# A change to a kernel

A Trainium2 kernel in raw Bass. Each change is traced through the code before it is run; then its result is given, and at the end why.

## The inputs

From the reference program:

~~~python
kernel_name = 'mk_adaln_attn_ffn_d1_seqx_r8_65ba74'
~~~

The reference program's inputs, by name, type and shape:

~~~text
x: float32 [4, 256, 256]
fside_BxSxS_0: float32 [4, 256, 256]
cond_512: float32 [4, 64]
L0_cond_w: float32 [256]
L0_cond_u: float32 [256]
L0_attn_Wq: float32 [256, 2048]
L0_attn_Wk: float32 [256, 512]
L0_attn_Wv: float32 [256, 512]
L0_attn_Wg: float32 [2048, 4]
L0_attn_Wd: float32 [512, 4]
L0_attn_Wo: float32 [2048, 256]
L0_cond2_w: float32 [256]
L0_cond2_u: float32 [256]
L0_ffn_gate_weight: float32 [64, 256]
L0_ffn_gate_up_weights: float32 [64, 256, 192]
L0_ffn_down_weights: float32 [64, 96, 256]
~~~

## The kernel

This version passes the check below. Parts that the changes do not touch are left out, as marked.

~~~python
from contextlib import ExitStack
import numpy as np
import concourse.bass as bass
from concourse import mybir
ALU = mybir.AluOpType
ACT = mybir.ActivationFunctionType
AX = mybir.AxisListType
F32 = mybir.dt.float32
F32R = mybir.dt.float32r
# ... lines 10 to 17 stand in the diff
EXP_CAP = 30.0
SIG_CAP = 88.0
BANK = 512
def adaln_attn_ffn(nc, x_t, side_t, cond, wu_t, wq_l, wk_l, wv_l, wq_t, wv_t, wgd_l, wo_l, gw_t, experts, out):
    _, NB, CC, T = side_t.shape
    C = CC * P
    NT = NB * T
    NTB = NT // P
    TB = T // P
    HD = P
    H = wq_l.shape[2] // HD
    KV = wk_l.shape[2] // HD
    G = H // KV
    NE = gw_t.shape[2]
    EW = experts.shape[2]
    I2 = (EW - C) // CC
    I = I2 // 2
    TD = cond.shape[1]
    TOPK = 8
    SCALE = float(HD) ** -0.5
    NU = NB * KV
# ... lines 39 to 59 stand in the diff
            return ctx.enter_context(nc.semaphore(name))
        ps = ctx.enter_context(nc.psum_tensor("ps", [P, 8, BANK], F32))
        o = 0
        def take(n):
            nonlocal o
            r = o
            o += n
            return r
        xT = at("xT", [P, CC, NT], take(8 * KIB))
# ... lines 69 to 81 stand in the diff
        dfac = tiny("dfac", [P, NB])
        ofac = tiny("ofac", [P, NB])
        wu = tiny("wu", [P, 8])
        edec = tiny("edec", [P, 2, 2])
# ... lines 86 to 92 left out
        ge = tiny("ge", [P, TB, KV])
        gs = tiny("gs", [P, TB, KV])
        gb = tiny("gb", [P, TB, KV])
# ... lines 96 to 106 stand in the diff
        eukv = at("eukv", [P, CC, T], take(2 * KIB))
        nf = at("nf", [P, CC, T], take(2 * KIB))
# ... lines 109 to 133 stand in the diff
        bm0 = [at(f"bm0_{i}", [P, KV, P], r2 + 8 * KIB + 2 * KIB * i) for i in range(2)]
        kh = at("kh", [P, KV, T], k0, F32R)
        kl = at("kl", [P, KV, T], k0 + 4 * KIB, F32R)
# ... lines 137 to 153 left out
        zero = at("zero", [P, RW], rows_off[0])
        rows = [at(f"rows{i}", [P, TOPK, RW], off) for i, off in enumerate(rows_off + [r3])]
        assert TOPK * RW * 4 <= 12 * KIB
        h0 = r1 + 6 * KIB
# ... lines 158 to 161 left out
        ones = at("ones", [P, P], h0 + 2 * KIB + 3072)
        ktop = at("ktop", [P, NTB, TOPK], h0 + 2 * KIB + 3584)
        before = at("before", [P, 3, NE], row_off)
        e_base = at("e_base", [P, NE], row_off + 768)
        pair_slot = at("pair_slot", [P, NTB, TOPK], row_off + 1024, U32)
        rtop = at("rtop", [P, TB, TOPK], row_off + 1280)
        rmx = at("rmx", [P, TB], row_off + 1344)
# ... lines 169 to 198 stand in the diff
            sem(n) for n in ("ld_cond", "ld_wu", "ld_gw", "ld_wk", "ld_wv", "ld_wq", "ld_wo"))
        ident_ready = sem("ident_ready")
# ... lines 201 to 208 left out
        dve_seq = sem("dve_seq")
# ... lines 210 to 224 left out
        scores, logits, exps, recips, norms = (sem(n) for n in ("scores", "logits", "exps", "recips", "norms"))
        pt_done, pt_copied = sem("pt_done"), sem("pt_copied")
        ot_done, ot_copied = sem("ot_done"), sem("ot_copied")
        out_done, x_added = sem("out_done"), sem("x_added")
        zeroed = sem("zeroed")
        sig2_ready, h2_full = sem("sig2_ready"), sem("h2_full")
        rt_logits, rt_shift, rt_exp, rt_pick, rt_comb = (
            sem(n) for n in ("rt_logits", "rt_shift", "rt_exp", "rt_pick", "rt_comb"))
        tri_zero, consts_ready, pad_set, ids_set = sem("tri_zero"), sem("consts_ready"), sem("pad_set"), sem("ids_set")
        h2_turned, x2_turned, rows_x, x2_copied = (sem(n) for n in ("h2_turned", "x2_turned", "rows_x", "x2_copied"))
        pos_done, rows_w, counted, cols_ready, cols_turned, rows_ready = (
            sem(n) for n in ("pos_done", "rows_w", "counted", "cols_ready", "cols_turned", "rows_ready"))
        sent = [sem("sent0"), sem("sent1")]
# ... lines 238 to 245 stand in the diff
        scattered = [sem(f"scattered{i}") for i in range(NOUT)]
# ... lines 247 to 278 left out
        turn_bank = lambda t: 4 if t == NTB - 1 else 3
        sent_ahead = lambda t: 16 * TOPK * (t // 2)
# ... lines 281 to 290 stand in the diff
        def _(sp):
# ... lines 292 to 294 left out
            sp.dma_start(cond_b[:], cond.rearrange("(o b) d -> o (b d)", o=1).to_broadcast([P, NB * TD])).then_inc(ld_cond, 16)
# ... lines 296 to 301 left out
            sp.dma_start(wk[:], wk_l).then_inc(ld_wk, 16)
            sp.dma_start(wv[:], wv_l).then_inc(ld_wv, 16)
# ... lines 304 to 308 left out
            for b in range(NB):
# ... lines 310 to 323 left out
                    sp.wait_ge(wq_lo, KV - 1 + b)
# ... lines 325 to 373 stand in the diff
            for i in range(2):
                sp.wait_ge(y_copied, i + 1)
                sp.dma_start(out_t[:, HB + 2 * i:HB + 2 * i + 2], pairs[0][:, HB + 2 * i:HB + 2 * i + 2]).then_inc(stored, 16)
            sp.wait_ge(stored, 48)
        @block.gpsimd
        def _(pool):
            nc.gpsimd.memset(ident[:], 0.0).then_inc(ident_ready, 1)
# ... lines 381 to 387 stand in the diff
            def cond_products(job):
# ... lines 389 to 391 left out
                nc.gpsimd.tensor_tensor(eukv[:], euk[:], vT[:, :, b * T:(b + 1) * T], ALU.mult).then_inc(cond_uv, 1)
            def cond_sums(job):
# ... lines 394 to 396 left out
                nc.gpsimd.tensor_tensor(df[:], df[:], euk[:], ALU.add).then_inc(cond_sum, 1)
                nc.gpsimd.tensor_tensor(nf[:], nf[:], eukv[:], ALU.add).then_inc(cond_sum, 1)
            def masks(b):
                pool.wait_ge(bm_loaded[b % 2], 32 * (b // 2 + 1))
                for m in (bm0[b % 2][:], bm1[b % 2][:, :, P:T]):
                    nc.gpsimd.affine_select(out=m, in_=m, compare_op=ALU.is_ge, fill=BIG, base=0,
                                            pattern=[[0, KV], [-1, P]], channel_multiplier=1).then_inc(bm_ready, 1)
# ... lines 404 to 445 left out
            for u in range(NU):
# ... lines 447 to 459 left out
                if u == KV:
                    pool.wait_ge(x_added, 1)
                    nc.gpsimd.memset(tri[:], 0.0).then_inc(tri_zero, 1)
                    pool.wait_ge(tri_zero, 1)
                    nc.gpsimd.affine_select(out=tri[:], in_=tri[:], compare_op=ALU.is_ge, fill=1.0, base=0,
# ... lines 465 to 470 stand in the diff
                    for r in rows[:2]:
                        nc.gpsimd.memset(r[:, :, C:RW], 0.0).then_inc(pad_set, 1)
                    pool.wait_ge(pad_set, 2)
                for t in sent_in(u):
                    if t == TB * QUICK:
                        send_rows(t, range(TOPK // 2, TOPK))
                    else:
                        number_rows(t)
                        if t == LAST[0] - 1:
# ... lines 480 to 488 stand in the diff
                for i, t in enumerate(LAST):
                    pool.wait_ge(rows_x, t + 1)
                    pool.wait_ge(rows_w, TOPK * LAST[0] + 2 * j + i + 1)
# ... lines 492 to 507 stand in the diff
            def link(ins):
                seq[0] += 1
                ins.then_inc(act_seq, 1)
                act.wait_ge(act_seq, seq[0])
            copy = lambda o_, i_, s=1.0: nc.scalar.activation(o_, i_, ACT.Copy, scale=s)
            def proj_hi_part(j):
# ... lines 514 to 517 left out
                if kind == "Q":
                    p3 = p.rearrange("p (m t) -> p m t", m=2)
                    copy(qh[:, 2 * h:2 * h + 2, :], p3[:, :, P:T], -SCALE)
                    copy(qf[:, 2 * h:2 * h + 2, :], p3[:, :, 0:P], -SCALE).then_inc(proj_hi, 1)
# ... lines 522 to 678 left out
            route_exp(NB - 1)
# ... lines 680 to 705 stand in the diff
        @block.vector
        def _(dve):
            seq = [0]
            def link(ins):
                seq[0] += 1
                ins.then_inc(dve_seq, 1)
                dve.wait_ge(dve_seq, seq[0])
# ... lines 713 to 1000 left out
            def last_hit(m):
# ... lines 1002 to 1005 left out
                V.scalar_tensor_tensor(out=hit[:, m % TOPK, :], in0=key[:, i, :], scalar=ktop[:, n, k:k + 1], in1=rcomb[:, i, :],
                                       op0=ALU.is_equal, op1=ALU.mult, accum_out=rows[row_buf(n)][:, k, C:C + 1]).then_inc(rows_w, 1)
# ... lines 1008 to 1014 left out
            dve.wait_ge(rows_w, TOPK * LAST[0])
            dve.wait_ge(sent[LAST[0] % 2], sent_ahead(LAST[0]))
# ... lines 1017 to 1019 left out
            dve.wait_ge(pt_done, 3 * NU)
# ... lines 1021 to 1080 stand in the diff
            ins.then_inc(y_ready, 1)
        @block.tensor
        def _(pe):
# ... lines 1084 to 1087 left out
            T_ = lambda o_, i_, n=P: nc.tensor.transpose(o_, i_, ident[0:n, 0:n])
# ... lines 1089 to 1306 left out
            nc.tensor.matmul(ps[:, 0, 0:NE], ones[:], before[:, NTB % 3, :], start=True, stop=True).then_inc(counted, 1)
            for k in range(4):
                if k >= 2:
                    pe.wait_ge(x2_copied, k - 1)
# ... lines 1311 to 1356 stand in the diff
                                           start=(r < 0), stop=(r == TOPK - 1))
# ... lines 1358 to 1378 left out
def kernel(**inputs):
    import numpy as _np
# ... lines 1381 to 1387 stand in the diff
    ne, inner, width = dn.shape
    packed = _np.zeros((ne, 128, 2 * gu.shape[2] + width), dn.dtype)
# ... lines 1390 to 1402 left out
~~~

## The check

Each version is built for the chip and then run in the instruction-level simulator with its race detector on. The run must end, and the outputs must be finite and agree with the reference within bounds. A version can fail by a data race, a semaphore race, a deadlock, NaN or inf, wrong values, a read of memory that it has not written, or a refusal by the build. The simulator fills memory that was never written with NaN and refuses most reads of bytes that still belong to an earlier tile.

## Change 1, to the kernel above

~~~diff
--- before.py
+++ after.py
@@ -10,8 +10,12 @@
 U32 = mybir.dt.uint32
 I32 = mybir.dt.int32
 SP_ENGINE = mybir.EngineType.SP
+PE_ENGINE = mybir.EngineType.PE
+ACT_ENGINE = mybir.EngineType.Activation
+DVE_ENGINE = mybir.EngineType.DVE
 P = 128
 KIB = 1024
+SLAB = 219 * KIB + 512
 BIG = float(2.0 ** 100)
 FLT_MIN = float(np.finfo(np.float32).tiny)
 FLT_BIG = 3.0e38
@@ -39,21 +43,25 @@
     RW = C + 4
     CAP = NT
     HALF = NT // 2
-    MORE = (NT * TOPK - NE) // P
-    TILES = NE + MORE
-    NMORE = CAP // P - 1
-    NBUF = 16
+    R = P // 2
+    MORE = P
+    NMORE = CAP // R - 1
+    NROW = 10
+    NCOPY = 4
+    LOADS = 16
+    PER = NE // LOADS
     NOUT = 8
     NPAIR = NT * TOPK
-    assert C == 256 and T == 256 and G == 4 and MORE < P and NTB == 8 and TOPK == 8
+    assert C == 256 and T == 256 and G == 4 and NTB == 8 and TOPK == 8
+    assert NE + (NT * TOPK - NE) // R <= NE + MORE and NE % (2 * LOADS) == 0
     bias_d = nc.dram_tensor("bias_rows", [NB, KV, T], F32, kind="Internal").ap()
     empty_d = nc.dram_tensor("empty_rows", [NB, KV, T], F32, kind="Internal").ap()
     slot_d = nc.dram_tensor("slot_rows", [NE * CAP, RW], F32, kind="Internal").ap()
     pair_d = nc.dram_tensor("pair_rows", [NPAIR, C], F32, kind="Internal").ap()
     with ExitStack() as ctx:
         slab_base = [0]
-        slab = ctx.enter_context(nc.sbuf_tensor("slab", [P, 206 * KIB // 4], F32))
-        base = nc.sbuf_base - 206 * KIB
+        slab = ctx.enter_context(nc.sbuf_tensor("slab", [P, SLAB // 4], F32))
+        base = nc.sbuf_base - SLAB
         def at(name, shape, off, dt=F32):
             return nc.alloc_sbuf_tensor_at(name, shape, dt, offset=base + off)
         def sem(name):
@@ -69,13 +77,13 @@
         vT = at("vT", [P, CC, NT], take(8 * KIB))
         sig = at("sig", [P, CC, NT], take(8 * KIB))
         ident = at("ident", [P, P], take(512))
-        small = take(2 * KIB)
+        small = take(2 * KIB + 256)
         so = [small]
         def tiny(name, shape):
             n = int(np.prod(shape[1:])) * 4
             t = at(name, shape, so[0])
             so[0] += (n + 31) // 32 * 32
-            assert so[0] <= small + 2 * KIB
+            assert so[0] <= small + 2 * KIB + 256
             return t
         tfsum = tiny("tfsum", [P, NB])
         tf = tiny("tf", [P, NB])
@@ -96,11 +104,26 @@
         bneg = tiny("bneg", [P, KV, TB])
         gwT = tiny("gwT", [P, CC, NE])
         iota_p = tiny("iota_p", [P, 1])
-        iota_r = tiny("iota_r", [P, 1])
         dump_p = tiny("dump_p", [P, 1])
         tile_no = tiny("tile_no", [P, 1])
+        upper = tiny("upper", [P, 1])
+        row_in = tiny("row_in", [P, 1])
+        row_back = tiny("row_back", [P, 1])
+        i_off = tiny("i_off", [P, NMORE])
+        t_cols = tiny("t_cols", [P, 3])
         wgd_sb = tiny("wgd_sb", [P, H + KV, KV])
-        cond_off = o
+        w_off = o
+        wqh = at("wqh", [P, CC, H * HD], take(16 * KIB), F32R)
+        wql = at("wql", [P, CC, H * HD], take(16 * KIB), F32R)
+        wk = at("wk", [P, CC, KV * HD], take(4 * KIB))
+        wv = at("wv", [P, CC, KV * HD], take(4 * KIB))
+        hf = at("hf", [P, 2, CC, T], take(4 * KIB))
+        hh = at("hh", [P, 2, CC, T], take(4 * KIB), F32R)
+        hl = at("hl", [P, 2, CC, T], take(4 * KIB), F32R)
+        free_projected = (o - w_off) // (PER * EW * 4)
+        k0 = take(8 * KIB)
+        qoff = take(8 * KIB)
+        free_scored = (o - w_off) // (PER * EW * 4)
         ek = at("ek", [P, CC, T], take(2 * KIB))
         ekv = at("ekv", [P, CC, T], take(2 * KIB))
         euk = at("euk", [P, CC, T], take(2 * KIB))
@@ -109,25 +132,19 @@
         df = at("df", [P, CC, T], take(2 * KIB))
         nb_ = at("nbk", [P, CC, T + 8], take(CC * (T + 8) * 4))
         db_ = at("dbk", [P, CC, T + 8], take(CC * (T + 8) * 4))
-        hf = at("hf", [P, 2, CC, T], take(4 * KIB))
-        hh = at("hh", [P, 2, CC, T], take(4 * KIB), F32R)
-        hl = at("hl", [P, 2, CC, T], take(4 * KIB), F32R)
-        proj_base = o
-        wqh = at("wqh", [P, CC, H * HD], take(16 * KIB), F32R)
-        wql = at("wql", [P, CC, H * HD], take(16 * KIB), F32R)
-        wk = at("wk", [P, CC, KV * HD], take(4 * KIB))
-        wv = at("wv", [P, CC, KV * HD], take(4 * KIB))
-        wo_off = o
+        v01 = take(16 * KIB)
         wo_sb = at("wo_sb", [P, H, C], take(16 * KIB))
-        k0 = take(8 * KIB)
         r2 = take(20 * KIB + 128)
-        v01 = take(16 * KIB)
-        qoff = take(8 * KIB)
+        free_kept = (o - w_off) // (PER * EW * 4)
         r1 = take(16 * KIB)
+        ei_row, ei_off = (at(n, [P, NE, NMORE], take(NE * NMORE * 4)) for n in ("ei_row", "ei_off"))
+        assert o <= w_off + NE * EW * 4
+        o = w_off + NE * EW * 4
         r3 = take(16 * KIB)
         row_off = take(3 * KIB)
         rows_off = [take(TOPK * RW * 4), r2 + 12 * KIB]
-        assert o <= 206 * KIB, o / KIB
+        spare = take(5 * KIB)
+        assert o <= SLAB, o / KIB
         wT = at("wT", [P, H, C], r2)
         wvT = at("wvT", [P, KV, C], r2 + 16 * KIB)
         bm1 = [at(f"bm1_{i}", [P, KV, T], r2 + 4 * KIB * i) for i in range(2)]
@@ -169,30 +186,31 @@
         rs8 = at("rs8", [P, TB], row_off + 1376)
         ri8 = at("ri8", [P, TB], row_off + 1408)
         cond_b = at("cond_b", [P, NB * TD], k0)
-        o = cond_off
-        i_off = at("i_off", [P, NMORE], take(32))
-        ei_row, t_left, t_num, t_has, t_ord, t_row, t_one = (
-            at(n, [P, NE, NMORE], take(NE * NMORE * 4)) for n in ("ei_row", "t_left", "t_num", "t_has", "t_ord", "t_row", "t_one"))
-        assert o <= proj_base
-        o = proj_base
-        wts = [at(f"wts{i}", [P, EW], take(EW * 4)) for i in range(NBUF)]
-        assert o <= wo_off
-        o = wo_off
-        xrow = [at(f"xrow{i}", [P, RW], take((RW * 4 + 31) // 32 * 32)) for i in range(NBUF)]
-        xg = [at(f"xg{i}", [P, CC, P], take(KIB)) for i in range(3)]
-        sact = [at(f"sact{i}", [P, I], take(I * 4)) for i in range(2)]
-        aact = [at(f"aact{i}", [P, I], take(I * 4)) for i in range(2)]
-        aT = [at(f"aT{i}", [P, P], take(512)) for i in range(2)]
-        eout = [at(f"eout{i}", [P, C], take(KIB)) for i in range(NOUT)]
-        t_cols = at("t_cols", [P, 2], take(32))
-        t_rows = at("t_rows", [P, P], take(512), I32)
-        valid = at("valid", [P, TILES + 1], take(512))
-        to_dump = at("to_dump", [P, TILES + 1], take(512))
-        dest = at("dest", [P, TILES + 1], take(512), U32)
-        assert o <= qoff
-        x2tm = at("x2tm", [P, NTB, C], qoff)
-        assert r1 + 5 * 8 * KIB <= 206 * KIB
-        pairs = [at(f"pairs{r}", [P, NTB, C], 8 * KIB * r if r < 3 else r1 + 8 * KIB * (r - 3)) for r in range(TOPK)]
+        t_left, t_num, t_has = (at(n, [P, NE, NMORE], off) for n, off in (
+            ("t_left", r1 + 12 * KIB), ("t_num", r1), ("t_has", h0)))
+        wts = at("wts", [P, NE * EW], w_off)
+        x2tm = at("x2tm", [P, NTB, C], 8 * KIB)
+        o = 16 * KIB
+        xg = [at(f"xg{i}", [P, 2, CC, P], take(2 * KIB)) for i in range(2)]
+        sact = at("sact", [P, 2, I], take(2 * I * 4))
+        aact = at("aact", [P, 2, I], take(2 * I * 4))
+        aT = at("aT", [P, 2, P], take(KIB))
+        valid = at("valid", [P, (NE + MORE) // 2], take(384))
+        to_dump = at("to_dump", [P, (NE + MORE) // 2], take(384))
+        dest = at("dest", [P, (NE + MORE) // 2], take(384), U32)
+        assert o <= 24 * KIB
+        o = spare
+        t_off = at("t_off", [P, 2, MORE // 2], take(512), I32)
+        t_rows = at("t_rows", [P, MORE], take(512), I32)
+        row_size = (RW * 4 + 31) // 32 * 32
+        xrow = [at(f"xrow{i}", [P, RW], take(row_size) if i < 3 else (i - 3) * row_size) for i in range(NROW)]
+        assert (NROW - 3) * row_size <= 8 * KIB
+        copy_gu = [at(f"copy_gu{i}", [P, CC * I2], r3 + i * CC * I2 * 4) for i in range(NCOPY)]
+        copy_dn = [at(f"copy_dn{i}", [P, C], r3 + NCOPY * CC * I2 * 4 + i * KIB) for i in range(NCOPY)]
+        assert o <= spare + 5 * KIB
+        eout = at("eout", [P, NOUT, C], rows_off[0])
+        eout_first = at("eout_first", [P, 3, C], r3 + 12 * KIB)
+        pairs = [at(f"pairs{r}", [P, NTB, C], w_off + 8 * KIB * r) for r in range(TOPK)]
         ld_side, ld_x = [sem(f"ld_side{b}") for b in range(NB)], sem("ld_x")
         ld_wgd, ld_wvt, ld_wtq = sem("ld_wgd"), sem("ld_wvt"), [sem(f"ld_wtq{i}") for i in range(4)]
         ld_cond, ld_wu, ld_gw, ld_wk, ld_wv, ld_wq, ld_wo = (
@@ -238,8 +256,9 @@
         last_sent = [sem(f"last_sent{j}") for j in range(TOPK)]
         cols_read = sem("cols_read")
         key_made = sem("key_made")
-        wts_ld = [sem(f"wts_ld{i}") for i in range(NBUF)]
-        rows_ld = [sem(f"rows_ld{i}") for i in range(NBUF)]
+        wts_ld = [sem(f"wts_ld{i}") for i in range(LOADS)]
+        rows_ld = [sem(f"rows_ld{i}") for i in range(NROW)]
+        gu_copied, dn_copied = sem("gu_copied"), sem("dn_copied")
         xt_done, xt_copied, gu_done, silu_done, act_ready, at_done, at_copied, dn_done, out_copied, dest_ready = (
             sem(n) for n in ("xt_done", "xt_copied", "gu_done", "silu_done", "act_ready", "at_done", "at_copied", "dn_done",
                              "out_copied", "dest_ready"))
@@ -281,10 +300,23 @@
         LAST = (NTB - 2, NTB - 1)
         row_buf = lambda t: 2 if t == NTB - 1 else t % 2
         last_bank = (2, 5)
-        pair_landing = lambda r, h: 16 * (len(range(2 * r + h, TILES, NBUF)) + 1)
-        COLS_FROM, COLS_AT = 9, 16
         HELD = NE - TOPK
-        SEQ = list(range(HELD)) + list(range(NE, TILES)) + list(range(HELD, NE))
+        FIXED, EXTRA = NE // 2, MORE // 2
+        SEQ = list(range(HELD // 2)) + list(range(FIXED, FIXED + EXTRA)) + list(range(HELD // 2, FIXED))
+        NDBL = len(SEQ)
+        pair_ld = [[wts_ld[2 * r + h] for h in range(2)] for r in range(TOPK)]
+        wts_landing = 16 * (PER // 2)
+        pair_landing = wts_landing + 16
+        GROUPS = [[d] for d in range(TOPK // 2)] + [[d, d + 1] for d in range(TOPK // 2, NDBL, 2)]
+        NG = len(GROUPS)
+        group_of = {d: g for g, ds in enumerate(GROUPS) for d in ds}
+        FIRST_EXTRA = SEQ.index(FIXED)
+        LAST_EXTRA = FIRST_EXTRA + EXTRA - 1
+        SINGLES = TOPK // 2
+        TABLE_AT = SINGLES + 1
+        AHEAD = 8
+        def out_rows(d):
+            return eout_first[:, d] if d < 3 else eout[:, d % NOUT]
         block = ctx.enter_context(nc.Block())
         HB = NTB // 2
         @block.sync
@@ -325,49 +357,69 @@
                 sp.dma_start(emp[b % 2][:].bitcast(F32), row(empty_d, P)).then_inc(em_loaded[b % 2], 16)
                 if b == 0:
                     sp.wait_ge(zeroed, 1)
-                    first_tile = slot_d.rearrange("(e r) c -> r e c", e=NE)[0:P]
-                    sp.dma_start(first_tile, zero[:].unsqueeze(1).to_broadcast([P, NE, RW])).then_inc(zeroed, 16)
-            def load_wts(t, e):
-                if t >= NBUF:
-                    sp.wait_ge(dn_done, t - NBUF + 1)
-                sp.dma_start(wts[t % NBUF][:], experts[e].rearrange("e p n -> p (e n)")).then_inc(wts_ld[t % NBUF], 16)
-            def load_rows(t, r):
-                if t >= NBUF:
-                    sp.wait_ge(act_ready, t - NBUF + 1)
-                    sp.wait_ge(dest_ready, t - NBUF + 1)
-                sp.dma_start(xrow[t % NBUF][:], slot_d[r, :]).then_inc(rows_ld[t % NBUF], 16)
+                    first_rows = slot_d.rearrange("(e r) c -> r e c", e=NE)[0:R]
+                    sp.dma_start(first_rows, zero[0:R].unsqueeze(1).to_broadcast([R, NE, RW])).then_inc(zeroed, 16)
+            def load_kept(i):
+                for e in range(i * PER, (i + 1) * PER, 2):
+                    sp.dma_start(wts[:, e * EW:(e + 2) * EW].rearrange("p (e n) -> p e n", e=2),
+                                 experts[e:e + 2].rearrange("e p n -> p e n")).then_inc(wts_ld[i], 16)
+            def load_rows(d, first):
+                if d >= NROW:
+                    sp.wait_ge(act_ready, group_of[d - NROW] + 1)
+                for h in range(2):
+                    sp.dma_start(xrow[d % NROW][h * R:(h + 1) * R], slot_d[first[h], :]).then_inc(rows_ld[d % NROW], 16)
             sp.wait_ge(proj_done, len(order))
-            for t in range(NBUF):
-                load_wts(t, slice(t, t + 1))
+            for i in range(free_projected):
+                load_kept(i)
+            sp.wait_ge(scores, 3 * NU)
+            for i in range(free_projected, free_scored):
+                load_kept(i)
+            sp.wait_ge(h2_full, NB)
+            sp.wait_ge(out_done, NB + TB)
+            for i in range(free_scored, free_scored + 2):
+                load_kept(i)
+            next_kept = free_scored + 2
             for i in range(2):
                 sp.wait_ge(sent[i], sent_ahead(LAST[i]))
-            for s, t in enumerate(SEQ):
-                if t < NE:
-                    if s >= NBUF:
-                        load_wts(s, slice(t, t + 1))
-                    if s < TOPK:
-                        sp.wait_ge(last_sent[s], 16 * len(LAST))
-                    load_rows(s, slice(t * CAP, t * CAP + P))
+            for k in range(TOPK):
+                sp.wait_ge(last_sent[k], 16 * len(LAST))
+                if k % 2 and k < TOPK - 1:
+                    load_kept(next_kept)
+                    next_kept += 1
+            sp.wait_ge(x2_turned, NTB // 2)
+            base_of = {}
+            for d in range(SINGLES, NDBL):
+                j = SEQ[d]
+                if j < FIXED:
+                    load_rows(d, [slice((2 * j + h) * CAP, (2 * j + h) * CAP + R) for h in range(2)])
                 else:
-                    if t == NE:
+                    m = j - FIXED
+                    if m == 0:
                         sp.wait_ge(rows_ready, 1)
-                    if (t - NE) % 8 == 0:
-                        n = min(8, TILES - t)
-                        _, first = nc.values_load_multi_w_load_instructions(
-                            t_rows[0:1, t - NE:t - NE + n], engines=[SP_ENGINE], min_val=0, max_val=NE * CAP - P,
+                    if m % AHEAD == 0:
+                        _, r16 = nc.values_load_multi_w_load_instructions(
+                            t_rows[0:1, 2 * m:2 * (m + AHEAD)], engines=[SP_ENGINE], min_val=0, max_val=NE * CAP - R,
                             skip_runtime_bounds_check_because="each is 0 or an expert's base plus at most its row count less one tile")
-                    r = first[(t - NE) % 8]
-                    load_wts(s, bass.ds(r // CAP, 1))
-                    load_rows(s, bass.ds(r, P))
+                        for k in range(AHEAD):
+                            base_of[m + k] = r16[2 * k:2 * k + 2]
+                    load_rows(d, [bass.ds(r, R) for r in base_of[m]])
+                if d % 2 == 1 and next_kept < LOADS:
+                    sp.wait_ge(wts_ld[next_kept - 1], wts_landing)
+                    if next_kept == free_kept:
+                        sp.wait_ge(rows_ready, 1)
+                    load_kept(next_kept)
+                    next_kept += 1
+            sp.wait_ge(dn_done, group_of[LAST_EXTRA] + 1)
             for r in range(TOPK):
-                last = TILES - TOPK + r
-                for i in range(NOUT) if r == 0 else [last % NOUT]:
-                    sp.wait_ge(scattered[i], 16 * len(range(i, last + 1, NOUT)))
+                last = NDBL - TOPK // 2 + r // 2
+                if r % 2 == 0:
+                    for i in range(NOUT) if r == 0 else [last % NOUT]:
+                        sp.wait_ge(scattered[i], 16 * len(range(i, last + 1, NOUT)))
                 k = TOPK - 1 - r
                 for h in range(2):
                     sp.dma_start(pairs[r][:, h * HB:(h + 1) * HB],
                                  pair_d[k * NT:(k + 1) * NT].rearrange("(p b) c -> p b c", p=P)[:, h * HB:(h + 1) * HB]
-                                 ).then_inc(wts_ld[2 * r + h], 16)
+                                 ).then_inc(pair_ld[r][h], 16)
             out_t = out.rearrange("b (j p) c -> p (b j) c", p=P)
             sp.wait_ge(y_ready, 1)
             sp.dma_start(out_t[:, 0:HB], x2tm[:, 0:HB]).then_inc(stored, 16)
@@ -381,7 +433,7 @@
             pool.wait_ge(ident_ready, 1)
             nc.gpsimd.affine_select(out=ident[:], in_=ident[:], compare_op=ALU.not_equal, fill=1.0, base=0,
                                     pattern=[[-1, P]], channel_multiplier=1).then_inc(ident_ready, 1)
-            for t_, b_, m_ in ((iota_p, 0, 1), (iota_r, P - 1, -1), (dump_p, NPAIR, 0), (tile_no, 1, 1)):
+            for t_, b_, m_ in ((iota_p, 0, 1), (dump_p, NPAIR, 0), (tile_no, 1, 1)):
                 nc.gpsimd.iota(t_[:], pattern=[[0, 1]], base=b_, channel_multiplier=m_, allow_small_or_imprecise_dtypes=True)
             def f32(a):
                 return a.bitcast(F32)
@@ -465,6 +517,11 @@
                                             pattern=[[-1, P]], channel_multiplier=1)
                     nc.gpsimd.memset(ones[:], 1.0)
                     nc.gpsimd.memset(before[:, 0, :], 0.0)
+                    nc.gpsimd.iota(i_off[:], pattern=[[R, NMORE]], base=R, channel_multiplier=0, allow_small_or_imprecise_dtypes=True)
+                    nc.gpsimd.iota(ei_row[:], pattern=[[CAP, NE], [R, NMORE]], base=0, channel_multiplier=0,
+                                   allow_small_or_imprecise_dtypes=True)
+                    nc.gpsimd.iota(ei_off[:], pattern=[[EW, NE], [0, NMORE]], base=0, channel_multiplier=0,
+                                   allow_small_or_imprecise_dtypes=True)
                     nc.gpsimd.iota(e_base[:], pattern=[[CAP, NE]], base=0, channel_multiplier=0,
                                    allow_small_or_imprecise_dtypes=True).then_inc(consts_ready, 1)
                     pool.wait_ge(zeroed, 17)
@@ -480,9 +537,6 @@
                             number_last_rows(LAST[1])
                         send_rows(t, range(TOPK))
             number_last_rows(LAST[0])
-            pool.wait_ge(x_added, NB)
-            nc.gpsimd.iota(i_off[:], pattern=[[P, NMORE]], base=P, channel_multiplier=0,
-                           allow_small_or_imprecise_dtypes=True).then_inc(consts_ready, 1)
             pool.wait_ge(ids_set, NTB)
             for j in range(TOPK):
                 k = TOPK - 1 - j
@@ -492,16 +546,13 @@
                     nc.gpsimd.indirect_dma_start(
                         out=slot_d, out_offset=bass.IndirectOffsetOnAxis(ap=pair_slot[:, t, k:k + 1], axis=0),
                         in_=rows[row_buf(t)][:, k, :], in_offset=None).then_inc(last_sent[j], 16)
-            nc.gpsimd.iota(ei_row[:], pattern=[[CAP, NE], [P, NMORE]], base=0, channel_multiplier=0,
-                           allow_small_or_imprecise_dtypes=True).then_inc(consts_ready, 1)
-            for t in range(TILES):
-                pool.wait_ge(out_copied, t + 1)
-                pool.wait_ge(dest_ready, t + 1)
-                if t >= NOUT:
-                    pool.wait_ge(scattered[t % NOUT], 16 * (t // NOUT))
+            for d in range(NDBL):
+                pool.wait_ge(out_copied, group_of[d] + 1)
+                if d >= NOUT:
+                    pool.wait_ge(scattered[d % NOUT], 16 * (d // NOUT))
                 nc.gpsimd.indirect_dma_start(
-                    out=pair_d, out_offset=bass.IndirectOffsetOnAxis(ap=dest[:, t:t + 1], axis=0),
-                    in_=eout[t % NOUT][:], in_offset=None, bounds_check=NPAIR - 1, oob_is_err=False).then_inc(scattered[t % NOUT], 16)
+                    out=pair_d, out_offset=bass.IndirectOffsetOnAxis(ap=dest[:, d:d + 1], axis=0),
+                    in_=out_rows(d), in_offset=None, bounds_check=NPAIR - 1, oob_is_err=False).then_inc(scattered[d % NOUT], 16)
         @block.scalar
         def _(act):
             seq = [0]
@@ -680,26 +731,78 @@
             for t in LAST:
                 fill_rows(t)
             load_table(ACT.Silu, 2)
+            def load_first_rows(d):
+                act.wait_ge(last_sent[2 * d], 16 * len(LAST))
+                act.wait_ge(last_sent[2 * d + 1], 16 * len(LAST))
+                for h in range(2):
+                    e = 2 * SEQ[d] + h
+                    nc.scalar.dma_start(xrow[d][h * R:(h + 1) * R], slot_d[e * CAP:e * CAP + R, :]).then_inc(rows_ld[d], 16)
+            def copy_turned(a):
+                n = len(GROUPS[a])
+                act.wait_ge(at_done, a + 1)
+                if a >= 1:
+                    act.wait_ge(dn_done, a)
+                copy(aT[0:I, 0:n, :], ps[0:I, 4, 0:n * P].rearrange("p (k t) -> p k t", k=n)).then_inc(at_copied, 1)
+            def silu(u):
+                n = len(GROUPS[u])
+                act.wait_ge(gu_done, u + 1)
+                if u >= 1:
+                    act.wait_ge(act_ready, u)
+                nc.scalar.activation(sact[:, 0:n, :], ps[:, 2 + u % 2, 0:n * I2].rearrange("p (k i) -> p k i", k=n)[:, :, 0:I],
+                                     ACT.Silu).then_inc(silu_done, 1)
+            def copy_out(a):
+                d, n = GROUPS[a][0], len(GROUPS[a])
+                act.wait_ge(dn_done, a + 1)
+                act.wait_ge(dest_ready, a + 1)
+                for x in GROUPS[a]:
+                    if x >= NOUT:
+                        act.wait_ge(scattered[x % NOUT], 16 * (x // NOUT))
+                if n == 1:
+                    copy(out_rows(d), ps[:, 6 + a % 2, 0:C]).then_inc(out_copied, 1)
+                else:
+                    copy(eout[:, d % NOUT:d % NOUT + n, :], ps[:, 6 + a % 2, 0:n * C].rearrange("p (k c) -> p k c", k=n)
+                         ).then_inc(out_copied, 1)
+            dn_off = {}
+            def copy_down(g):
+                for d in GROUPS[g]:
+                    m = SEQ[d] - FIXED
+                    if m < 0:
+                        continue
+                    if m == 0:
+                        act.wait_ge(rows_ready, 1)
+                        for i in range(LOADS):
+                            act.wait_ge(wts_ld[i], wts_landing)
+                        for i in range(3):
+                            act.wait_ge(scattered[i], 16)
+                    if m % AHEAD == 0:
+                        _, o8 = nc.values_load_multi_w_load_instructions(
+                            t_off[0:1, 1, m:m + AHEAD], engines=[ACT_ENGINE], min_val=0, max_val=(NE - 1) * EW,
+                            skip_runtime_bounds_check_because="each is 0 or an expert's number times the width of its weights")
+                        for k in range(AHEAD):
+                            dn_off[m + k] = o8[k]
+                    if m >= NCOPY:
+                        act.wait_ge(dn_done, group_of[FIRST_EXTRA + m - NCOPY] + 1)
+                    copy(copy_dn[m % NCOPY][0:I], wts[0:I, bass.ds(dn_off[m] + CC * I2, C)]).then_inc(dn_copied, 1)
+            load_first_rows(0)
             for k in range(NTB // 2):
                 act.wait_ge(x2_turned, k + 1)
                 copy(x2tm[:, 2 * k:2 * k + 2, :], ps[:, 6 + k % 2, :].rearrange("p (t c) -> p t c", t=2)).then_inc(x2_copied, 1)
-            for s in range(TILES + 3):
-                u, a, d = s - 1, s - 2, s - 3
-                if 0 <= u < TILES:
-                    act.wait_ge(gu_done, u + 1)
-                    if u >= 2:
-                        act.wait_ge(act_ready, u - 1)
-                    nc.scalar.activation(sact[u % 2][:], ps[:, 2 + u % 2, 0:I], ACT.Silu).then_inc(silu_done, 1)
-                if 0 <= a < TILES:
-                    act.wait_ge(at_done, a + 1)
-                    if a >= 2:
-                        act.wait_ge(dn_done, a - 1)
-                    copy(aT[a % 2][0:I, :], ps[0:I, 4 + a % 2, 0:P]).then_inc(at_copied, 1)
-                if 0 <= d < TILES:
-                    act.wait_ge(dn_done, d + 1)
-                    if d >= NOUT:
-                        act.wait_ge(scattered[d % NOUT], 16 * (d // NOUT))
-                    copy(eout[d % NOUT][:], ps[:, 6 + d % 2, 0:C]).then_inc(out_copied, 1)
+            for g in range(SINGLES):
+                if g:
+                    load_first_rows(g)
+                silu(g)
+                copy_turned(g)
+                copy_out(g)
+            for g in range(SINGLES, NG + 2):
+                u, a = g - 1, g - 2
+                if a >= SINGLES:
+                    copy_turned(a)
+                if SINGLES <= u < NG:
+                    silu(u)
+                if a >= SINGLES:
+                    copy_out(a)
+                if g < NG:
+                    copy_down(g)
             for i in range(2):
                 act.wait_ge(pe_folded, i + 1)
                 copy(pairs[0][:, HB + 2 * i:HB + 2 * i + 2], ps[:, i, :].rearrange("p (b c) -> p b c", b=2)).then_inc(y_copied, 1)
@@ -1021,60 +1124,112 @@
             dve.wait_ge(pad_set, 3)
             for m in range(1, TOPK * len(LAST)):
                 last_hit(m)
-            dve.wait_ge(consts_ready, 2)
+            link(V.tensor_scalar(upper[:], iota_p[:], float(R), float(R), ALU.is_ge, ALU.mult))
+            link(V.tensor_tensor(row_in[:], iota_p[:], upper[:], ALU.subtract))
+            link(V.tensor_scalar(row_back[:], row_in[:], -1.0, float(R - 1), ALU.mult, ALU.add))
             dve.wait_ge(counted, 1)
             cnt = ps[:, 0, 0:NE]
             flat = lambda a: a.rearrange("p e i -> p (e i)")
-            link(V.tensor_scalar(valid[:, 0:NE], cnt, iota_p[:, 0:1], None, ALU.is_gt))
-            link(V.tensor_scalar(to_dump[:, 0:NE], valid[:, 0:NE], 1.0, dump_p[:, 0:1], ALU.is_lt, ALU.mult))
+            part = lambda h: slice(h * R, (h + 1) * R)
+            for h in range(2):
+                ins = V.tensor_scalar(valid[part(h), 0:FIXED], ps[part(h), 0, h:NE:2], row_in[part(h), 0:1], None, ALU.is_gt)
+            link(ins)
+            link(V.tensor_scalar(to_dump[:, 0:FIXED], valid[:, 0:FIXED], 1.0, dump_p[:, 0:1], ALU.is_lt, ALU.mult))
             V.tensor_tensor(t_left[:], cnt.unsqueeze(2).to_broadcast([P, NE, NMORE]),
                             i_off[:].unsqueeze(1).to_broadcast([P, NE, NMORE]), ALU.subtract).then_inc(cols_read, 1)
             dve.wait_ge(cols_read, 1)
             def tile_table(step):
                 if step == 0:
-                    V.tensor_scalar(t_num[:], t_left[:], float(P), None, ALU.min)
+                    V.tensor_scalar(t_num[:], t_left[:], float(R), None, ALU.min)
                     link(V.tensor_scalar(t_has[:], t_left[:], 0.0, None, ALU.is_gt))
                 elif step == 1:
-                    V.tensor_tensor_scan(out=flat(t_ord[:]), data0=ones[:, 0:1].to_broadcast([P, NE * NMORE]), data1=flat(t_has[:]),
+                    V.tensor_tensor_scan(out=flat(t_left[:]), data0=ones[:, 0:1].to_broadcast([P, NE * NMORE]), data1=flat(t_has[:]),
                                          initial=0.0, op0=ALU.mult, op1=ALU.add)
-                    dve.wait_ge(consts_ready, 3)
-                    link(V.tensor_tensor(t_row[:], t_num[:], ei_row[:], ALU.add))
-                elif step == 2:
-                    link(V.tensor_tensor(t_ord[:], t_ord[:], t_has[:], ALU.mult))
+                    link(V.tensor_tensor(ei_row[:], t_num[:], ei_row[:], ALU.add))
+                    link(V.tensor_tensor(t_left[:], t_left[:], t_has[:], ALU.mult))
                 elif step < 5:
-                    of = (t_row, t_num)[step - 3]
-                    link(V.scalar_tensor_tensor(out=flat(t_one[:]), in0=flat(t_ord[:]), scalar=tile_no[:, 0:1], in1=flat(of[:]),
-                                                op0=ALU.is_equal, op1=ALU.mult, accum_out=t_cols[:, step - 3:step - 2]))
+                    of = (ei_row, t_num, ei_off)[step - 2]
+                    link(V.scalar_tensor_tensor(out=flat(t_has[:]), in0=flat(t_left[:]), scalar=tile_no[:, 0:1], in1=flat(of[:]),
+                                                op0=ALU.is_equal, op1=ALU.mult, accum_out=t_cols[:, step - 2:step - 1]))
                     if step == 4:
-                        V.tensor_copy(t_one[:, 0, 0:1], t_cols[:, 0:1]).then_inc(cols_ready, 1)
+                        V.tensor_copy(t_has[:, 0, 0:1], t_cols[:, 0:1]).then_inc(cols_ready, 1)
                 else:
                     dve.wait_ge(cols_turned, 1)
+                    V.tensor_copy(t_off[:], ps[:, 5, 2 * P:3 * P].rearrange("p (m h) -> p h m", h=2))
                     V.tensor_copy(t_rows[:], ps[:, 5, 0:P]).then_inc(rows_ready, 1)
-                    link(V.tensor_scalar(valid[:, NE:TILES], ps[:, 5, P:P + MORE], iota_r[:, 0:1], None, ALU.is_gt))
-                    V.tensor_scalar(to_dump[:, NE:TILES], valid[:, NE:TILES], 1.0, dump_p[:, 0:1], ALU.is_lt, ALU.mult).then_inc(cols_read, 1)
-            for s in range(TILES + 1):
-                u = s - 1
-                if s < TILES:
-                    dve.wait_ge(xt_done, s + 1)
-                    if s >= 3:
-                        dve.wait_ge(gu_done, s - 2)
-                    V.tensor_copy(xg[s % 3][:], ps[:, s % 2, 0:C].rearrange("p (a t) -> p a t", a=CC)).then_inc(xt_copied, 1)
-                    if SEQ[s] == NE:
-                        dve.wait_ge(cols_read, 2)
-                    V.scalar_tensor_tensor(out=dest[:, s:s + 1], in0=xrow[s % NBUF][:, C + 1:C + 2], scalar=valid[:, SEQ[s]:SEQ[s] + 1],
-                                           in1=to_dump[:, SEQ[s]:SEQ[s] + 1], op0=ALU.mult, op1=ALU.add).then_inc(dest_ready, 1)
-                    if s == COLS_AT:
-                        tile_table(5)
-                    elif COLS_FROM <= s < COLS_FROM + 5:
-                        tile_table(s - COLS_FROM)
-                if u >= 0:
-                    dve.wait_ge(silu_done, u + 1)
-                    if u >= 2:
-                        dve.wait_ge(at_done, u - 1)
-                    V.scalar_tensor_tensor(out=aact[u % 2][:], in0=sact[u % 2][:], scalar=xrow[u % NBUF][:, C:C + 1],
-                                           in1=ps[:, 2 + u % 2, I:I2], op0=ALU.mult, op1=ALU.mult).then_inc(act_ready, 1)
+                    for h in range(2):
+                        ins = V.tensor_scalar(valid[part(h), FIXED:FIXED + EXTRA], ps[part(h), 5, P + h:2 * P:2], row_back[part(h), 0:1],
+                                              None, ALU.is_gt)
+                    link(ins)
+                    V.tensor_scalar(to_dump[:, FIXED:FIXED + EXTRA], valid[:, FIXED:FIXED + EXTRA], 1.0, dump_p[:, 0:1], ALU.is_lt,
+                                    ALU.mult).then_inc(cols_read, 1)
+            def copy_turned_rows(g):
+                n = len(GROUPS[g])
+                dve.wait_ge(xt_done, g + 1)
+                if g >= 2:
+                    dve.wait_ge(gu_done, g - 1)
+                V.tensor_copy(xg[g % 2][:, 0:n].rearrange("p k a t -> p (k a t)"), ps[:, g % 2, 0:n * C]).then_inc(xt_copied, 1)
+            def find_rows(g):
+                if GROUPS[g][0] == FIRST_EXTRA:
+                    dve.wait_ge(cols_read, 2)
+                for d in GROUPS[g]:
+                    j = SEQ[d]
+                    ins = V.scalar_tensor_tensor(out=dest[:, d:d + 1], in0=xrow[d % NROW][:, C + 1:C + 2], scalar=valid[:, j:j + 1],
+                                                 in1=to_dump[:, j:j + 1], op0=ALU.mult, op1=ALU.add)
+                ins.then_inc(dest_ready, 1)
+            def weigh(u):
+                dve.wait_ge(silu_done, u + 1)
+                if u >= 1:
+                    dve.wait_ge(at_done, u)
+                for k, d in enumerate(GROUPS[u]):
+                    ins = V.scalar_tensor_tensor(out=aact[:, k, :], in0=sact[:, k, :], scalar=xrow[d % NROW][:, C:C + 1],
+                                                 in1=ps[:, 2 + u % 2, k * I2 + I:(k + 1) * I2], op0=ALU.mult, op1=ALU.mult)
+                ins.then_inc(act_ready, 1)
+            gu_off = {}
+            def copy_gate_up(g):
+                for d in GROUPS[g]:
+                    m = SEQ[d] - FIXED
+                    if m < 0:
+                        continue
+                    if m == 0:
+                        dve.wait_ge(rows_ready, 1)
+                        for i in range(LOADS):
+                            dve.wait_ge(wts_ld[i], wts_landing)
+                    if m % AHEAD == 0:
+                        _, o8 = nc.values_load_multi_w_load_instructions(
+                            t_off[0:1, 1, m:m + AHEAD], engines=[DVE_ENGINE], min_val=0, max_val=(NE - 1) * EW,
+                            skip_runtime_bounds_check_because="each is 0 or an expert's number times the width of its weights")
+                        for k in range(AHEAD):
+                            gu_off[m + k] = o8[k]
+                    if m >= NCOPY:
+                        dve.wait_ge(gu_done, group_of[FIRST_EXTRA + m - NCOPY] + 1)
+                    V.tensor_copy(copy_gu[m % NCOPY][:], wts[:, bass.ds(gu_off[m], CC * I2)]).then_inc(gu_copied, 1)
+            for g in range(SINGLES):
+                copy_turned_rows(g)
+                find_rows(g)
+                weigh(g)
+                if g == 0:
+                    tile_table(0)
+                elif g == 1:
+                    tile_table(1)
+                elif g == 2:
+                    tile_table(2)
+                    tile_table(3)
+                else:
+                    tile_table(4)
+            for g in range(SINGLES, NG + 1):
+                u = g - 1
+                if g < NG:
+                    copy_turned_rows(g)
+                    find_rows(g)
+                if g == TABLE_AT:
+                    tile_table(5)
+                if u >= SINGLES:
+                    weigh(u)
+                if g + 1 < NG:
+                    copy_gate_up(g + 1)
             for r in range(TOPK):
-                dve.wait_ge(wts_ld[2 * r], pair_landing(r, 0))
+                dve.wait_ge(pair_ld[r][0], pair_landing)
                 ins = V.tensor_tensor(x2tm[:, 0:HB], x2tm[:, 0:HB], pairs[r][:, 0:HB], ALU.add)
                 if r + 1 < TOPK:
                     link(ins)
@@ -1311,46 +1466,100 @@
                 turn_tokens(xT, k, x2_turned)
             pe.wait_ge(cols_read, 1)
             pe.wait_ge(x2_copied, NTB // 2)
-            for s in range(TILES + 3):
-                u, a, d = s - 1, s - 2, s - 3
-                if s < TILES:
-                    pe.wait_ge(rows_ld[s % NBUF], 16 * (s // NBUF + 1))
-                    if s >= 2:
-                        pe.wait_ge(xt_copied, s - 1)
+            off_of = {}
+            def turn_rows(g):
+                if g >= 2:
+                    pe.wait_ge(xt_copied, g - 1)
+                for k, d in enumerate(GROUPS[g]):
+                    pe.wait_ge(rows_ld[d % NROW], 32 * (d // NROW + 1))
                     for cc in range(CC):
-                        ins = T_(ps[:, s % 2, cc * P:(cc + 1) * P], xrow[s % NBUF][:, cc * P:(cc + 1) * P])
-                    ins.then_inc(xt_done, 1)
-                if 0 <= u < TILES:
-                    pe.wait_ge(wts_ld[u % NBUF], 16 * (u // NBUF + 1))
-                    pe.wait_ge(xt_copied, u + 1)
-                    if u >= 2:
-                        pe.wait_ge(act_ready, u - 1)
+                        ins = T_(ps[:, g % 2, (k * CC + cc) * P:(k * CC + cc + 1) * P], xrow[d % NROW][:, cc * P:(cc + 1) * P])
+                ins.then_inc(xt_done, 1)
+            def turn_act(a):
+                pe.wait_ge(act_ready, a + 1)
+                if a >= 1:
+                    pe.wait_ge(at_copied, a)
+                for k in range(len(GROUPS[a])):
+                    ins = T_(ps[0:I, 4, k * P:(k + 1) * P], aact[:, k, :])
+                ins.then_inc(at_done, 1)
+            def gate_up(u):
+                for d in GROUPS[u]:
+                    m = SEQ[d] - FIXED
+                    if m == 0:
+                        pe.wait_ge(rows_ready, 1)
+                        for i in range(LOADS):
+                            pe.wait_ge(wts_ld[i], wts_landing)
+                    if 0 <= m and m % AHEAD == 0:
+                        _, o8 = nc.values_load_multi_w_load_instructions(
+                            t_off[0:1, 0, m:m + AHEAD], engines=[PE_ENGINE], min_val=0, max_val=(NE - 1) * EW,
+                            skip_runtime_bounds_check_because="each is 0 or an expert's number times the width of its weights")
+                        for k in range(AHEAD):
+                            off_of[m + k] = o8[k]
+                pe.wait_ge(xt_copied, u + 1)
+                if u >= 2:
+                    pe.wait_ge(act_ready, u - 1)
+                for k, d in enumerate(GROUPS[u]):
+                    j = SEQ[d]
+                    if j < FIXED:
+                        pe.wait_ge(wts_ld[2 * j // PER], wts_landing)
+                    else:
+                        m = j - FIXED
+                        pe.wait_ge(gu_copied, m + 1)
                     for cc in range(CC):
-                        ins = nc.tensor.matmul(ps[:, 2 + u % 2, 0:I2], xg[u % 3][:, cc, :], wts[u % NBUF][:, cc * I2:(cc + 1) * I2],
-                                               start=(cc == 0), stop=(cc == CC - 1))
-                    ins.then_inc(gu_done, 1)
-                if 0 <= a < TILES:
-                    pe.wait_ge(act_ready, a + 1)
-                    if a >= 2:
-                        pe.wait_ge(at_copied, a - 1)
-                    if a == COLS_AT - 1:
-                        pe.wait_ge(cols_read, 2)
-                    T_(ps[0:I, 4 + a % 2, 0:P], aact[a % 2][:]).then_inc(at_done, 1)
-                if s == COLS_AT:
+                        for h in range(2):
+                            if j < FIXED:
+                                w = (2 * j + h) * EW + cc * I2
+                                moving = wts[:, w:w + I2]
+                            elif h == 0:
+                                moving = wts[:, bass.ds(off_of[m] + cc * I2, I2)]
+                            else:
+                                moving = copy_gu[m % NCOPY][:, cc * I2:(cc + 1) * I2]
+                            ins = nc.tensor.matmul(ps[h * R:(h + 1) * R, 2 + u % 2, k * I2:(k + 1) * I2],
+                                                   xg[u % 2][:, k, cc, h * R:(h + 1) * R], moving, start=(cc == 0), stop=(cc == CC - 1))
+                ins.then_inc(gu_done, 1)
+            def down(a):
+                pe.wait_ge(at_copied, a + 1)
+                if a >= 2:
+                    pe.wait_ge(out_copied, a - 1)
+                for k, d in enumerate(GROUPS[a]):
+                    j = SEQ[d]
+                    if j >= FIXED:
+                        m = j - FIXED
+                        pe.wait_ge(dn_copied, m + 1)
+                    for h in range(2):
+                        if j < FIXED:
+                            w = (2 * j + h) * EW + CC * I2
+                            moving = wts[0:I, w:w + C]
+                        elif h == 0:
+                            moving = wts[0:I, bass.ds(off_of[m] + CC * I2, C)]
+                        else:
+                            moving = copy_dn[m % NCOPY][0:I, :]
+                        ins = nc.tensor.matmul(ps[h * R:(h + 1) * R, 6 + a % 2, k * C:(k + 1) * C], aT[0:I, k, h * R:(h + 1) * R], moving,
+                                               start=True, stop=True)
+                ins.then_inc(dn_done, 1)
+            for g in range(SINGLES):
+                turn_rows(g)
+                gate_up(g)
+                turn_act(g)
+                down(g)
+            for g in range(SINGLES, NG + 2):
+                u, a = g - 1, g - 2
+                if g < NG:
+                    turn_rows(g)
+                if a >= SINGLES:
+                    turn_act(a)
+                if g == TABLE_AT:
                     pe.wait_ge(cols_ready, 1)
-                    pe.wait_ge(at_copied, a)
-                    for k in range(2):
+                    for k in range(3):
                         ins = T_(ps[:, 5, k * P:(k + 1) * P], t_cols[:, k:k + 1].to_broadcast([P, P]))
                     ins.then_inc(cols_turned, 1)
-                if 0 <= d < TILES:
-                    pe.wait_ge(at_copied, d + 1)
-                    if d >= 2:
-                        pe.wait_ge(out_copied, d - 1)
-                    nc.tensor.matmul(ps[:, 6 + d % 2, 0:C], aT[d % 2][0:I, :], wts[d % NBUF][0:I, CC * I2:EW],
-                                     start=True, stop=True).then_inc(dn_done, 1)
+                if SINGLES <= u < NG:
+                    gate_up(u)
+                if a >= SINGLES:
+                    down(a)
             for r in range(-1, TOPK):
                 if r >= 0:
-                    pe.wait_ge(wts_ld[2 * r + 1], pair_landing(r, 1))
+                    pe.wait_ge(pair_ld[r][1], pair_landing)
                 for i in range(2):
                     terms = x2tm if r < 0 else pairs[r]
                     ins = nc.tensor.matmul(ps[:, i, :], ident[:], terms[:, HB + 2 * i:HB + 2 * i + 2].rearrange("p b c -> p (b c)"),
@@ -1381,7 +1590,7 @@
     import concourse.bacc as _bacc
     from concourse import mybir as _mybir
     from concourse.bass_utils import run_bass_kernel_spmd as _run
-    nc = _bacc.Bacc("TRN2", target_bir_lowering=False, num_devices=1)
+    nc = _bacc.Bacc("TRN2", target_bir_lowering=False, num_devices=1, dynamic_dma_scratch_size=4096)
     arrays, args = {}, []
     inputs = dict(inputs, **laid_out(_np, inputs))
     gu, dn = inputs["L0_ffn_gate_up_weights"], inputs["L0_ffn_down_weights"]
~~~

### Trace

1. The diff in order, without judgement.
   - Constants: `SLAB` becomes 219.5 KiB and three engine names are added. `R = 64`, `MORE = 128`, `NROW = 10`, `NCOPY = 4` and `LOADS = 16` are set.
   - SBUF layout: the projection buffers and `hf/hh/hl` move to `w_off`, and one `wts` covers all experts. `x2tm` moves over `vT`, `xg`/`sact`/`aT`/`valid` over `sig`, and `xrow` over `spare` and `xT`. `eout` goes over `rows[0]`, and the copy buffers over `r3`.
   - SP: `load_kept`, paired `load_rows`, new pair loads.
   - Pool: iotas move before `consts_ready` 1; the scatter loop is now over 96 doubles.
   - ACT: first row loads, grouped silu/copies, `copy_down`.
   - DVE: the half-tile table and `copy_gate_up`.
   - PE: M=64 matmuls into partition halves of banks 2/3 and 6/7.
   - Host: scratch is 4096.

2. Sizes. `wqh` of 16 KiB gives H=16, KV=4; NT=1024, NB=4. `before` ends at 768 B, so NE=64. The old 16 `wts` buffers in 40 KiB give EW ≤ 640. NMORE=15, so `ei_row` and `ei_off` take 3840 B each.

3. Does the slab fit? From `w_off` = 27392 B: 68 KiB to the end of `qoff`, 12 KiB of conditioning, 4224 B for `nb_`/`db_`, 32 KiB, 20 KiB+128, 16 KiB and 7680 B. That is 163584 B = 159.75 KiB. The assert against 64·EW·4 forces EW=640 (163840 B), so I=96, I2=192. Then 27392+163840 = 191232; +16384+3072+8320+5120 = 224128 B, against `SLAB` 224768. With 4096 B of scratch this is 228864 of 229376. It fits, with 512 B left for anything unseen.

4. Small areas. Over `sig`: 4096+1536+1024+1152 = 7808 ≤ 8192. In `spare`: 1024+3·1056 = 4192 ≤ 5120. In `xT`: 7·1056 = 7392 ≤ 8192. Copies in `r3`: 6144+4096 = 10240, below `eout_first` at 12288. All close.

5. Do the weight loads overwrite live data? Each load is 10 KiB, so `free_projected`=5, `free_scored`=6, `free_kept`=13.
   - Loads 0–4 (0–50 KiB) follow `proj_done`.
   - Load 5 reaches `k0`, after all `scores`.
   - Loads 6 and 7 take `qoff` and conditioning, after `h2_full` and `out_done`.
   - Loads 8–10 take `v01` and part of `wo_sb`. Loads 11 and 12 come at d=5,7 and touch `rows[1]`; SP has waited `sent[1]`.
   - Load 13 at d=9 touches `t_num` and waits `rows_ready`; 14 and 15 follow.

   The last readers of `hf` and the conditioning buffers are in left-out lines; no printed line contradicts the waits.

6. Does `rows_ready` deadlock with SP? SP needs it at d=9. DVE reaches `tile_table(5)` at g=5, needing rows 6,7, already issued. PE transposes `t_cols` in g=5 before `gate_up(4)`, needing `cols_ready` from g=3. No cycle.

7. Table values. Extra tiles number at most (8192−64)/64 = 127 ≤ 128. Row = e·1024+64i+n with n=min(left,64), so the new rows sit at positions 64−n..63. The test n > 63−p, from `row_back`, selects exactly those. Unused tiles read row 0. Offset columns 2m+h become `t_off[h,m]`; PE uses h=0, the copies h=1. In the table, `ei_off` is used last, before load 15 overwrites it.

8. Groups: 4 singles and 46 pairs, NG=50. `FIRST_EXTRA`=28 lies in group 16 and `LAST_EXTRA`=91 in group 47.
   - `xg` waits `gu_done >= g-1`; the single `sact` waits `act_ready >= u`; `aact` waits `at_done >= u`; `aT` waits `dn_done >= a`. Each names the prior user.
   - `xrow` for d=10 waits `act_ready` 1; a middle trip, d=40, waits group 17+1... Corrected: `group_of[30]`=17, so the value is 18, which is right.
   - `rows_ld` receives 32 per double, from ACT for d<4 and SP later; the waits use 32·(d//10+1).

9. Can the copy buffers deadlock? `copy_down(g)` needs `dn_done` of group g−2, already met by `copy_out(g-2)` above it. `copy_gate_up(g+1)` needs `gu_done` of g−1, which `weigh(g-1)` has already implied. PE `down(g-2)` needs `dn_copied` from ACT's loop g−2. All order properly.

10. PSUM. Each half matmul writes partitions 0–63 or 64–127, so quadrants 0,1 or 2,3. The Trainium skill (PSUM page) says that `first_mm` clears a bank only over the written quadrants. Interleaving h inside cc is therefore safe, and k=1 starts after k=0 has finished. Widths are 384 and 512 columns, one bank each. Bank 4 is guarded by `at_copied`, 6/7 by `out_copied`, 2/3 by `act_ready`. ACT and DVE are never in bank 2/3 at once, because `weigh` waits `silu_done` and `silu` waits `act_ready`. In the expert loop, bank 5 is used only by the table.

11. Dynamic slices: the largest is 40320+384+256 = 40960, the width of `wts`. All consumers first wait for every `wts_ld` at 32. Register sets overlap when `down(u-1)` uses old offsets after `gate_up(u)` loads eight more; the loaded values are separate Python objects, so names are not overwritten.

12. Output buffers. `eout[:,3]` over `rows[0]` is first written after `load_first_rows(3)` has waited `last_sent[6]` and `[7]`; earlier ones passed at g<3. `eout` pairs start at even d%8. Scatter waits 16·(d//8) match.

13. Pair loads. Rank k=7−r can come from expert at most 56+r, double 28+r//2, d=92+r//2. That equals `NDBL - 4 + r // 2`. The destinations cover 64 KiB from `w_off`; remaining experts 56–63 lie from 140 KiB. `wts_ld` goes 32 → 48, matching `pair_landing`.

14. ACT's new reads of `slot_d`: does anything order tile 5's scatters before `load_first_rows(0)`? SP waits `sent[i]` for both parities; ACT prints only `last_sent` waits. Tile 7 uses `rows[2]`, so its fill may or may not wait `sent[1]`. `fill_rows` is left out, and so are the waits in `send_rows`. By the DMA page of the Trainium skill, queue order alone would not order them. `fill_rows(t)` for both LAST tiles precedes the loads on ACT, and `sent_ahead(7)` would cover tile 5 if it waits there. This stays open, without printed proof of a fault.

15. `xrow[3]` over `xT`: ACT's DMA comes after all four `x2_turned` waits, and SP also waits `x2_turned`. `x2tm` over `vT` is written after PE's turns. `xg` over `sig` follows the DVE work that signals `h2_full`. These close as far as printed.

16. Weighing: counts, table arithmetic, space and bank use all close. The riskiest new access is ACT's load of the first rows from `slot_d`, closed on the printed side by `last_sent[2 * d]`/`[2 * d + 1]` for LAST tiles and left open for tile 5. A race there would be the first failure. The forecast is a pass.

Verdict before the run: it passes the check (chance of passing: 71 in 100).

### Result

The version passed the check. It also gave the right result on a Trainium2 chip.

## Why change 1 passed

A near version failed with a data race:

~~~text
RaceCondition: Single-core race (core 0)
WRITE(wts_158) without proper synchronization with prior op READ(t_left_152) which is DVE instruction #710, but this WRITE is only synchronized with DVE instructions through #698. The current op is SDMA packets on HWDGE queue of SP (qSPDynamicHW) engines 0,1,2,3,4,5,6,7,8,9,10,11,12,13,14,15 (#74 on engine 0).
[cut]
~~~

From that version to this one:

~~~diff
--- before.py
+++ after.py
@@ -136,4 +136,5 @@
         wo_sb = at("wo_sb", [P, H, C], take(16 * KIB))
         r2 = take(20 * KIB + 128)
+        free_kept = (o - w_off) // (PER * EW * 4)
         r1 = take(16 * KIB)
         ei_row, ei_off = (at(n, [P, NE, NMORE], take(NE * NMORE * 4)) for n in ("ei_row", "ei_off"))
@@ -186,8 +187,6 @@
         ri8 = at("ri8", [P, TB], row_off + 1408)
         cond_b = at("cond_b", [P, NB * TD], k0)
-        t_left, t_num, t_has, t_ord, t_row, t_one = (
-            at(n, [P, NE, NMORE], off) for n, off in (
-                ("t_left", r2), ("t_num", r2 + NE * NMORE * 4), ("t_has", r2 + 2 * NE * NMORE * 4),
-                ("t_ord", r1), ("t_row", r1 + 12 * KIB), ("t_one", r2)))
+        t_left, t_num, t_has = (at(n, [P, NE, NMORE], off) for n, off in (
+            ("t_left", r1 + 12 * KIB), ("t_num", r1), ("t_has", h0)))
         wts = at("wts", [P, NE * EW], w_off)
         x2tm = at("x2tm", [P, NTB, C], 8 * KIB)
@@ -380,12 +379,13 @@
             for i in range(free_scored, free_scored + 2):
                 load_kept(i)
-            sp.wait_ge(sent[0], sent_ahead(LAST[0]))
-            sp.wait_ge(sent[1], sent_ahead(LAST[1]))
-            sp.wait_ge(wts_ld[free_scored + 1], wts_landing)
-            load_kept(free_scored + 2)
+            next_kept = free_scored + 2
+            for i in range(2):
+                sp.wait_ge(sent[i], sent_ahead(LAST[i]))
             for k in range(TOPK):
                 sp.wait_ge(last_sent[k], 16 * len(LAST))
+                if k % 2 and k < TOPK - 1:
+                    load_kept(next_kept)
+                    next_kept += 1
             sp.wait_ge(x2_turned, NTB // 2)
-            next_kept = free_scored + 3
             base_of = {}
             for d in range(SINGLES, NDBL):
@@ -406,4 +406,6 @@
                 if d % 2 == 1 and next_kept < LOADS:
                     sp.wait_ge(wts_ld[next_kept - 1], wts_landing)
+                    if next_kept == free_kept:
+                        sp.wait_ge(rows_ready, 1)
                     load_kept(next_kept)
                     next_kept += 1
@@ -1142,14 +1144,14 @@
                     link(V.tensor_scalar(t_has[:], t_left[:], 0.0, None, ALU.is_gt))
                 elif step == 1:
-                    V.tensor_tensor_scan(out=flat(t_ord[:]), data0=ones[:, 0:1].to_broadcast([P, NE * NMORE]), data1=flat(t_has[:]),
+                    V.tensor_tensor_scan(out=flat(t_left[:]), data0=ones[:, 0:1].to_broadcast([P, NE * NMORE]), data1=flat(t_has[:]),
                                          initial=0.0, op0=ALU.mult, op1=ALU.add)
-                    link(V.tensor_tensor(t_row[:], t_num[:], ei_row[:], ALU.add))
-                    link(V.tensor_tensor(t_ord[:], t_ord[:], t_has[:], ALU.mult))
+                    link(V.tensor_tensor(ei_row[:], t_num[:], ei_row[:], ALU.add))
+                    link(V.tensor_tensor(t_left[:], t_left[:], t_has[:], ALU.mult))
                 elif step < 5:
-                    of = (t_row, t_num, ei_off)[step - 2]
-                    link(V.scalar_tensor_tensor(out=flat(t_one[:]), in0=flat(t_ord[:]), scalar=tile_no[:, 0:1], in1=flat(of[:]),
+                    of = (ei_row, t_num, ei_off)[step - 2]
+                    link(V.scalar_tensor_tensor(out=flat(t_has[:]), in0=flat(t_left[:]), scalar=tile_no[:, 0:1], in1=flat(of[:]),
                                                 op0=ALU.is_equal, op1=ALU.mult, accum_out=t_cols[:, step - 2:step - 1]))
                     if step == 4:
-                        V.tensor_copy(t_one[:, 0, 0:1], t_cols[:, 0:1]).then_inc(cols_ready, 1)
+                        V.tensor_copy(t_has[:, 0, 0:1], t_cols[:, 0:1]).then_inc(cols_ready, 1)
                 else:
                     dve.wait_ge(cols_turned, 1)
~~~

The easiest place to break is a weight load landing on the tile table's scratch while DVE still reads it. Each `load_kept` writes 10240 B from `w_off`. `r1` starts 139520 B in, so `free_kept` is 13 and loads 0 to 12 end at 133120, below every table buffer. `t_num` (`r1`) falls in load 13; `t_has` (`h0`) in load 14; `t_left` (`r1 + 12 * KIB`) in 14 and 15; `ei_row` and `ei_off` in 15. SP reaches load 13 at d=9 and first runs `if next_kept == free_kept: sp.wait_ge(rows_ready, 1)`. DVE signals that only after `cols_turned`, which PE signals after `cols_ready`, after the last scan of the table.

In the near version `t_left` stood at `r2`, bytes 118912 to 122752, inside load 11 (112640 to 122880). With `next_kept = free_scored + 3` that load came at d=9, behind only `wts_ld[next_kept - 1]`, which orders it after another DMA and not after DVE. The message names WRITE(wts) against READ(t_left) by DVE #710, ordered only through #698; load 11 is the only weight load that covers those bytes. The rule, from the message and the code: a DMA that reuses bytes must be ordered, by a wait or an explicit drain, after all earlier compute reads and writes of them. The chip gave the right result.

The trace in hindsight. The forecast was right. Step 5 decided it, with step 6 showing that the `rows_ready` wait cannot deadlock. Step 5 is false in "Loads 11 and 12 come at d=5,7 and touch `rows[1]`": `rows[1]` starts 131200 B from `w_off`, and load 11 ends at 122880, so only load 12 and load 13 touch it. Its list for loads 8 to 10 leaves out `nb_` and `db_`, 81920 to 86144 B from `w_off`, which load 8 overwrites. It also named only `t_num`, without placing `t_has` and `t_left` in loads 14 and 15. Step 14 rested on left-out lines (`fill_rows`, `send_rows`), as did parts of steps 5 and 15. The pass shows that the race detector found those accesses ordered; the unseen waits themselves stay unseen.

To carry over. When DMA loads are spread over memory that still holds scratch tables, compute each load's byte range against each table buffer. For the first load that overlaps one, find a wait that follows the last compute read or write, since a wait on the previous load's semaphore does not cover it.
